# A change to a kernel

A Trainium2 kernel in Tile for eight cores. Each change is traced through the code before it is run; then its result is given, and at the end why.

## The inputs

From the reference program:

~~~python
kernel_name = 'mk_decoder_postln_d1_seqx_r4_7e9924'
~~~

The reference program's inputs, by name, type and shape, before any split over the cores:

~~~text
x: bfloat16 [4, 1024, 256]
ctx_1024: bfloat16 [4, 77, 256]
L0_attn_w_q: bfloat16 [256, 256]
L0_attn_w_k: bfloat16 [256, 256]
L0_attn_w_v: bfloat16 [256, 256]
L0_attn_w_o: bfloat16 [256, 256]
L0_xattn_Wq: bfloat16 [256, 256]
L0_xattn_bq: bfloat16 [256]
L0_xattn_Wk: bfloat16 [256, 256]
L0_xattn_bk: bfloat16 [256]
L0_xattn_Wv: bfloat16 [256, 256]
L0_xattn_bv: bfloat16 [256]
L0_ffn_gate_w: bfloat16 [256, 8]
L0_ffn_gate_b: bfloat16 [8]
L0_ffn_w1: bfloat16 [8, 256, 1024]
L0_ffn_b1: bfloat16 [8, 1024]
L0_ffn_w2: bfloat16 [8, 1024, 256]
L0_ffn_b2: bfloat16 [8, 256]
~~~

## The kernel

This version passes the check below. Parts that the changes do not touch are left out, as marked.

~~~python
import concourse.bass as bass
import concourse.tile as tile
from concourse import mybir
from concourse.masks import make_identity
F32 = mybir.dt.float32
F16 = mybir.dt.float16
BF = mybir.dt.bfloat16
I32 = mybir.dt.int32
ACT = mybir.ActivationFunctionType
ALU = mybir.AluOpType
AX = mybir.AxisListType
ET = mybir.EngineType
# ... lines 13 to 15 left out
def kernel(tc, ins, outs):
    nc = tc.nc
    V, S, T, G = nc.vector, nc.scalar, nc.tensor, nc.gpsimd
    pid = nc.sync.partition_id()
    half = pid % 2
    cst = tc.alloc_tile_pool(name="cst", bufs=1)
    wk = tc.alloc_tile_pool(name="wk", bufs=2)
    ps = tc.alloc_tile_pool(name="ps", bufs=2, space=bass.MemoryType.PSUM)
    def sb(shape, dt, name, tag=None):
        return cst.tile(shape, dt, name=name, tag=tag or name)
    x = ins["x"]
    xs = sb([128, 8, 256], BF, "xs")
    raw = {}
    def ldw(key, nm, eng):
        raw[key] = sb([128, 2, 256], BF, "w_" + key)
        eng.dma_start(out=raw[key][:], in_=ins[nm][:, :].rearrange("(t p) d -> p t d", p=128))
    ldw("q", "L0_attn_w_q", nc.scalar)
    ldw("k", "L0_attn_w_k", nc.scalar)
    nc.sync.dma_start(out=xs[:, 0:4, :], in_=x[0, bass.ds(half * 512, 512), :].rearrange("(p t) d -> p t d", p=128))
    nc.sync.dma_start(out=xs[:, 4:8, :], in_=x[0, bass.ds(512 - half * 512, 512), :].rearrange("(p t) d -> p t d", p=128))
    ldw("v", "L0_attn_w_v", nc.sync)
    ldw("o", "L0_attn_w_o", nc.sync)
    ctx = sb([77, 256], BF, "ctx")
    nc.sync.dma_start(out=ctx[:], in_=ins["ctx_1024"][0])
    for nm in ("Wq", "Wk", "Wv"):
        ldw("c" + nm, "L0_xattn_" + nm, nc.sync)
    bq = sb([128, 2, 1], BF, "bq")
    bk = sb([128, 2, 1], BF, "bk")
    bv = sb([1, 256], BF, "bv")
    gw = sb([128, 2, 8], BF, "gw")
    gb = sb([1, 8], BF, "gb")
    b2 = sb([8, 256], BF, "b2")
    w1 = sb([128, 8, 2, 1024], BF, "w1")
    w2 = sb([128, 8, 8, 256], BF, "w2")
    b1z = sb([128, 1024], BF, "b1z")
    sel = sb([128, 8, 256], BF, "sel")
    with nc.allow_non_contiguous_dma(reason="small"):
        nc.sync.dma_start(out=bq[:], in_=ins["L0_xattn_bq"][:].rearrange("(t p o) -> p t o", p=128, o=1))
        nc.sync.dma_start(out=bk[:], in_=ins["L0_xattn_bk"][:].rearrange("(t p o) -> p t o", p=128, o=1))
    nc.sync.dma_start(out=bv[:], in_=ins["L0_xattn_bv"][:].rearrange("(o d) -> o d", o=1))
    nc.sync.dma_start(out=gw[:], in_=ins["L0_ffn_gate_w"][:, :].rearrange("(t p) e -> p t e", p=128))
# ... lines 57 to 92 stand in the diff
    def xt(c, pro=False):
        p = ps.tile([128, 2, 4, 2, 128], BF, name="tpx", tag="sc") if pro else None
        for dh in range(2):
            q = p[:, dh, :, 0] if pro else ms([128, 4, 128], BF, "tpx")[:]
            for t in range(4):
                T.transpose(q[:, t, :], xs[:, 4 * c + t, dh * 128:(dh + 1) * 128], idb[:])
            o = xT[:, dh, c * 512:(c + 1) * 512].rearrange("p (t f) -> p t f", t=4)
            if dh == 0 or not pro:
                V.tensor_copy(o, q)
            else:
                S.activation(o, q, ACT.Copy)
    def wt(key):
        p = ms([128, 2, 2, 128], BF, "tpw")
        for dh in range(2):
            for ot in range(2):
                T.transpose(p[:, dh, ot, :], raw[key][:, ot, dh * 128:(dh + 1) * 128], idb[:])
        if key == "q":
            S.activation(wT[key][:, :, :, 0:16], p[:].rearrange("p a o (h d) -> p a (o h) d", d=16), ACT.Copy)
        elif key == "k":
            V.tensor_copy(wT[key][:, :, :, 0:16], p[:].rearrange("p a o (h d) -> p a (o h) d", d=16))
        else:
            V.tensor_copy(wT[key][:], p[:].rearrange("p a o d -> p a (o d)"))
    ksum = sb([128, 4], F32, "ksum")
    def wg(nm, g, dh):
        return wT[nm][:, dh, 4 * g:4 * g + 4, :].rearrange("p h d -> p (h d)")
    def proj_k(g, c, act=False):
        kp = ps.tile([128, 512], F32, name="kp", tag="avB", bufs=1) if act else ms([128, 512], F32, "kp")
        for dh in range(2):
            T.matmul(kp[:], lhsT=wg("k", g, dh), rhs=xT[:, dh, c * 512:(c + 1) * 512], start=dh == 0, stop=dh == 1)
        if c == 0:
            V.tensor_reduce(ksum[:, g:g + 1], kp[:, 0:256], axis=AX.X, op=ALU.add, apply_absolute_value=True)
        if act:
            S.activation(KT[:, g, c * 512:(c + 1) * 512], kp[:], ACT.Identity, bias=one16[:])
        else:
            V.tensor_scalar(KT[:, g, c * 512:(c + 1) * 512], kp[:], one16[:], None, op0=ALU.add)
    qps = {}
    def proj_q1(g, act=False):
        qp = ps.tile([128, 512], F32, name="qp", tag="avA", bufs=1) if act else ms([128, 512], F32, "qp")
        for dh in range(2):
            T.matmul(qp[:], lhsT=wg("q", g, dh), rhs=xT[:, dh, 0:512], start=dh == 0, stop=False, skip_group_check=True)
        aq = wk.tile([128, 512], F16, name="aq")
        if act:
            S.activation(aq[:], qp[:], ACT.Abs)
        else:
            V.tensor_copy(aq[:], qp[:])
            aqi = aq[:].bitcast(mybir.dt.uint16)
            V.tensor_single_scalar(aqi, aqi, 0x7FFF, op=ALU.bitwise_and)
        qps[g] = qp, aq
    def proj_q2(g, act=False):
        qp, aq = qps.pop(g)
        bl = wk.tile([128, 128], F16, name="bl")
        V.tensor_scalar(bl[:], blk[:], ksum[:, g:g + 1], -2.0 / 256.0, op0=ALU.mult, op1=ALU.mult)
        T.matmul(qp[:], lhsT=bl[:], rhs=aq[:], start=False, stop=True, skip_group_check=True)
        if act:
            for cs in (slice(0, 256), slice(256, 512)):
                V.tensor_scalar(Qz[:, g, 0, cs], qp[:, cs], mk[:, 0:1], None, op0=ALU.mult)
                S.activation(Qz[:, g, 1, cs], qp[:, cs], ACT.Copy, scale=mk[:, 1:2])
        else:
# ... lines 151 to 157 stand in the diff
            for dh in range(2):
                T.matmul(vp[:, k2, :], lhsT=xT[:, dh, (kt + k2) * 128:(kt + k2 + 1) * 128], rhs=wT["v"][:, dh, :],
                         start=dh == 0, stop=dh == 1)
        V.tensor_copy(VA[:, kt:kt + 2, :, 0:16], vp[:].rearrange("p k (h d) -> p k h d", d=16))
    ctxT = sb([128, 2, 77], BF, "ctxT")
    bkf = sb([128, 2, 1], F32, "bkf")
    K2T = sb([128, 2, 77], F16, "K2T")
    V2 = sb([77, 256], F16, "V2")
    GT = sb([128, 2, 77], F16, "GT")
    gbr = sb([1, 77], F16, "gbr")
    idh = sb([128, 128], F16, "idh")
    iotaf = sb([128, 128], F32, "iotaf")
    iob = sb([128, 128], BF, "iob")
# ... lines 171 to 192 stand in the diff
                T.transpose(p[:, g, :], wo[:, ot, 4 * g:4 * g + 4, :].rearrange("p h d -> p (h d)"), idb[:])
            V.tensor_copy(woT[:, :, ot * 128:(ot + 1) * 128], p[:])
            yield
    def context():
        wt("cWq")
        p = ms([128, 2, 128], BF, "tpc")
        for dh in range(2):
            T.transpose(p[:, dh, 0:77], ctx[:, dh * 128:(dh + 1) * 128], idb[:77, :77])
        V.tensor_copy(ctxT[:], p[:, :, 0:77])
        yield
        p = ms([128, 2, 77], F32, "k2p")
        for oh in range(2):
            for dh in range(2):
                T.matmul(p[:, oh, :], lhsT=raw["cWk"][:, dh, oh * 128:(oh + 1) * 128], rhs=ctxT[:, dh, :],
                         start=dh == 0, stop=dh == 1)
        for oh in range(2):
            V.tensor_scalar(K2T[:, oh, :], p[:, oh, :], bkf[:, oh, :], None, op0=ALU.add)
        yield
        p = ms([77, 256], F32, "v2p")
        for dh in range(2):
            T.matmul(p[:], lhsT=ctxT[:, dh, :], rhs=raw["cWv"][:, dh, :], start=dh == 0, stop=False)
        T.matmul(p[:], lhsT=ones[:, :77], rhs=bv[:], start=False, stop=True)
        V.tensor_copy(V2[:], p[:])
        yield
        p = ms([128, 2, 77], F32, "gp")
        for dh in range(2):
            for oh in range(2):
                T.matmul(p[:, dh, :], lhsT=wT["cWq"][:, oh, dh * 128:(dh + 1) * 128], rhs=K2T[:, oh, :],
                         start=oh == 0, stop=oh == 1)
        V.tensor_copy(GT[:], p[:])
        p = ms([1, 77], F32, "gbp")
        for oh in range(2):
            T.matmul(p[:], lhsT=bq[:, oh, :], rhs=K2T[:, oh, :], start=oh == 0, stop=oh == 1)
        V.tensor_copy(gbr[:], p[:])
        yield
    CH = [(0, 256), (256, 128), (384, 128)]
    AO = sb([128, 4, 512], F16, "AO")
    RL = sb([128, 4, 16], F32, "RL")
# ... lines 231 to 242 stand in the diff
                for j in range(4):
                    for r in range(2):
                        T.matmul(av[r][32 * j:32 * j + 32, :], lhsT=VA[64 * r:64 * r + 64, kt, 4 * g + j, :],
                                 rhs=P[64 * r:64 * r + 64, j // 2, k, j % 2, :], start=kt == 0, stop=kt == 7,
# ... lines 247 to 254 stand in the diff
                V.reciprocal(rr, lb[:, 16::32])
                V.transpose(lb[:], rr.unsqueeze(2).broadcast_to([128, nq // 32, 32]))
                G.tensor_tensor(AO[:, g, q0:q0 + nq], s[:], lb[:], op=ALU.mult)
        for c, (q0, nq) in enumerate(CH):
            nk = 256 // nq
            for g in range(4):
                for i in range(8 // nk):
                    sc = ps.tile([128, 2, nk, 2, nq], F32, name="sc", tag="sc")
                    for k in range(nk):
                        kt = nk * i + k
                        for cc in range(4):
                            for r in range(2):
                                T.matmul(sc[32 * cc:32 * cc + 32, r, k],
                                         lhsT=KT[64 * r:64 * r + 64, g, kt * 128 + 32 * cc:kt * 128 + 32 * cc + 32],
                                         rhs=Qz[64 * r:64 * r + 64, g, :, q0:q0 + nq], start=True, stop=True,
                                         skip_group_check=True, tile_position=(64 * r, 32 * cc))
# ... lines 271 to 289 stand in the diff
            V.bn_stats(st[:], y3[:, t, :])
            V.bn_aggr(mv[:, t, :], st[:])
        ve = wk.tile([128, nt], F32, name="ve" + nm)
# ... lines 293 to 298 stand in the diff
        p = ms([128, 2, nt, 128], F16, "tpa")
        for dh in range(2):
            for t in range(nt):
                T.transpose(p[:, dh, t, :], src[:, t, dh * 128:(dh + 1) * 128], idh[:])
        V.tensor_copy(dst[:], p[:].rearrange("p a t f -> p a (t f)"))
    st = {}
    def chain(c):
# ... lines 306 to 322 stand in the diff
        sp = ms([128, nt, 77], F32, "sp")
        for t in range(nt):
            for dh in range(2):
                T.matmul(sp[:, t, :], lhsT=x1T[:, dh, t * 128:(t + 1) * 128], rhs=GT[:, dh, :], start=dh == 0, stop=False)
            T.matmul(sp[:, t, :], lhsT=ones[:], rhs=gbr[:], start=False, stop=True)
        mx = wk.tile([128, nt], F32, name="mx")
        V.tensor_reduce(mx[:], sp[:], axis=AX.X, op=ALU.max)
        nm = wk.tile([128, nt], F32, name="nm")
        V.tensor_scalar_mul(nm[:], mx[:], -1.0 / 16.0)
        A = wk.tile([128, nt, 77], F16, name="A")
        sm = wk.tile([128, nt], F32, name="sm")
        for t in range(nt):
            S.activation(A[:, t, :], sp[:, t, :], ACT.Exp, bias=nm[:, t:t + 1], scale=1.0 / 16.0, accum_out=sm[:, t:t + 1])
        rc = wk.tile([128, nt], F32, name="rc")
        V.reciprocal(rc[:], sm[:])
        yield 0.13 * nt, 1.4 if fast[0] else 2.0
        p = ms([77, nt, 128], F16, "tA")
        for t in range(nt):
            T.transpose(p[:, t, :], A[:, t, :], idh[:])
        AT = wk.tile([77, nt, 128], F16, name="AT")
        V.tensor_copy(AT[:], p[:])
        yield 0.07 * nt, 0.8
# ... lines 345 to 356 stand in the diff
        lp = ms([128, nt, 8], F32, "lp")
        for t in range(nt):
            for dh in range(2):
                T.matmul(lp[:, t, :], lhsT=x2T[:, dh, t * 128:(t + 1) * 128], rhs=gw[:, dh, :], start=dh == 0, stop=False)
            T.matmul(lp[:, t, :], lhsT=ones[:], rhs=gb[:], start=False, stop=True)
        lg = wk.tile([128, nt, 8], F32, name="lg")
        V.tensor_copy(lg[:], lp[:])
        m8 = wk.tile([128, nt, 8], F32, name="m8")
        for t in range(nt):
            V.max(m8[:, t, :], lg[:, t, :])
        mask = wk.tile([128, nt, 8], BF, name="mask")
        V.tensor_tensor(mask[:], lg[:], m8[:, :, 1:2].broadcast_to([128, nt, 8]), op=ALU.is_ge)
        yield 0.12 * nt, 1.1
        pc = ms([128, 2, nt, 8], F32, "pc")
        mf = mask[:].rearrange("p t e -> p (t e)")
        T.matmul(pc[:, 0].rearrange("p t e -> p (t e)"), lhsT=triu[:], rhs=mf, start=True, stop=True)
# ... lines 373 to 397 stand in the diff
            cnti[0:1, 0:8], engines=(ET.PE, ET.DVE, ET.Activation), min_val=1, max_val=128,
            skip_runtime_bounds_check_because="counts of 128 tokens clamped to at least 1")
        def shapes(eng, mults):
            one = eng.to_reg(1)
            consts = {k: eng.to_reg(k) for k in sorted({m for m in mults if m > 1} | {128})}
            spec = [(regs[e], m) for e in range(8) for m in mults]
            handles = []
            for q in range(0, len(spec), 4):
                part = spec[q:q + 4]
                rg = [eng.shape_register(16 * (c % 2) + q + i) for i in range(len(part))]
                eng.move_shape(rg, [[(one, n), (consts[128], consts[m]) if m > 1 else (one, one), (one, one), (one, one)]
                                    for n, m in part])
                handles += rg
            return {(e, m): handles[len(mults) * e + i] for e in range(8) for i, m in enumerate(mults)}
# ... lines 412 to 429 stand in the diff
        def ev(e, on_act, m, out, in_, relu=False):
            if on_act and fast[0]:
                r = hS[e, m]
                S.activation(out.shape_from_register(r), in_.shape_from_register(r), ACT.Relu if relu else ACT.Copy)
            else:
                r = hV[e, m]
                o, i = out.shape_from_register(r), in_.shape_from_register(r)
                if relu:
                    V.tensor_scalar(o, i, 0.0, None, op0=ALU.max)
                else:
                    V.tensor_copy(o, i)
        def flat(a):
            return a.rearrange("p a t s -> p (a t) s")
        def gather(e):
            xg = ms([128, 2, nt, 128], F32, "xg")
            r1 = hT[e, 1]
            for dh in range(2):
                for t in range(nt):
                    T.matmul(xg[:, dh, t, :].shape_from_register(r1), lhsT=x2s[c][:, t, dh * 128:(dh + 1) * 128],
                             rhs=OH[:, t, e, :].shape_from_register(r1), start=True, stop=True)
            xgs[e] = wk.tile([128, 2, nt, 128], BF, name="xgs")
            ev(e, False, 2 * nt, flat(xgs[e][:]), flat(xg[:]))
        def up_bank(e, hw, f0, n):
            r2 = hT[e, nt]
            for f in range(n):
                fc = f0 + f
                for dh in range(2):
                    T.matmul(hw[:, f].shape_from_register(r2) if nt == 2 else hw[:, f, 0].shape_from_register(r2),
# ... lines 458 to 461 left out
                T.matmul(hw[:, f].shape_from_register(r2) if nt == 2 else hw[:, f, 0].shape_from_register(r2),
                         lhsT=b1z[:, fc * 128:(fc + 1) * 128],
                         rhs=(se if nt == 2 else se[:, 0]).shape_from_register(r2), start=False, stop=True)
        def up(e):
            hh[e] = wk.tile([128, 8, nt, 128], BF, name="h")
            if fast[0]:
                n = 2 * per
                for i in range(8 // n):
                    hw = ps.tile([128, n, nt, 128], F32, name="hw", tag="sc")
                    up_bank(e, hw, n * i, n)
                    ev(e, (e + i) % 2 == 1 if nt == 1 else i == 1, 8, flat(hh[e][:, n * i:n * i + n]), flat(hw[:]), True)
                    yield
            else:
                for i in range(8 // per):
                    hw = ms([128, per, nt, 128], F32, "hp")
                    up_bank(e, hw, per * i, per)
                    ev(e, False, 4, flat(hh[e][:, per * i:per * i + per]), flat(hw[:]), True)
                    if i % 2 == 1:
                        yield
        def down(e):
            r2 = hT[e, nt]
            yT = ms([128, 2, nt, 128], F32, "yT")
            for q in range(2):
                for dh in range(2):
                    for fc in range(4 * q, 4 * q + 4):
                        T.matmul((yT[:, dh] if nt == 2 else yT[:, dh, 0]).shape_from_register(r2),
                                 lhsT=w2[:, e, fc, dh * 128:(dh + 1) * 128],
                                 rhs=(hh[e][:, fc] if nt == 2 else hh[e][:, fc, 0]).shape_from_register(r2),
                                 start=q == 0 and dh == 0 and fc == 0, stop=q == 1 and fc == 7, skip_group_check=True)
# ... lines 491 to 498 stand in the diff
                for dh in range(2):
                    T.transpose(yp[:, t, dh * 128:(dh + 1) * 128], yts[e][:, dh, t, :], idb[:])
            if fast[0]:
                S.activation(ysb[:, e, 0:nt], yp[:], ACT.Copy)
            else:
                V.tensor_copy(ysb[:, e, 0:nt], yp[:])
            todo.append(e)
        def scatter(limit):
            if not acc:
                acc.append(ps.tile([128, nt, 256], F32, name="acc", tag="avA", bufs=1) if fast[0]
                           else ms([128, nt, 256], F32, "acc"))
                for t in range(nt):
                    T.matmul(acc[0][:, t, :], lhsT=c8s[:, t, :], rhs=b2[:], start=t == 0, stop=False, skip_group_check=True)
            for _ in range(min(limit, len(todo))):
                e = todo.pop(0)
                for t in range(nt):
# ... lines 515 to 603 stand in the diff
                                           repeat="R p f -> S p R f")
            cc.wait_inc(recv, 16, acquire=[every[c][:]])
        of = outs[0][:, :, :].rearrange("b (h p t) d -> p (b h) t d", p=128, h=2)
        for r in range(0, 8, 4):
# ... lines 608 to 654 stand in the diff
                break
            used = step()
            if used is None:
                now[0] = max(now[0], min(s[2] for s in eligible()))
            else:
                now[0] += used
        assert not live
    for p_ in (ps, wk, cst):
        p_.release()
~~~

## The check

Each version is built for the chip and then run in the instruction-level simulator with its race detector on. The run must end, and the outputs must be finite and agree with the reference within bounds. A version can fail by a data race, a semaphore race, a deadlock, NaN or inf, wrong values, a read of memory that it has not written, or a refusal by the build. The simulator fills memory that was never written with NaN and refuses most reads of bytes that still belong to an earlier tile. Tile gives a tile its slot at its first write; tiles of one tag take their slots in the order in which the code first writes them, while other ready work may be reordered; a deadlock over slots is found when the kernel is built.

## Change 1, to the kernel above

~~~diff
--- before.py
+++ after.py
@@ -57,36 +57,41 @@
     nc.sync.dma_start(out=gb[:], in_=ins["L0_ffn_gate_b"][:].rearrange("(o d) -> o d", o=1))
     nc.sync.dma_start(out=b2[:], in_=ins["L0_ffn_b2"][:, :])
     idb = sb([128, 128], BF, "idb")
-    make_identity(nc, idb[:])
     KT = sb([128, 4, 1024], F16, "KT")
     Qz = sb([128, 4, 2, 512], F16, "Qz")
     VA = sb([128, 8, 16, 32], F16, "VA")
-    G.memset(VA[:].rearrange("p a b c -> p (a b c)").bitcast(F32), 0.0)
-    G.memset(VA[:, :, :, 16:17], 1.0)
     mk = sb([128, 2], F32, "mk")
-    for a in range(2):
-        for r in range(4):
-            V.memset(mk[32 * r:32 * r + 32, a:a + 1], 1.0 if r % 2 == a else 0.0)
     wT = {}
     for nm in ("q", "k"):
         wT[nm] = sb([128, 2, 16, 32], BF, "wT_" + nm)
-        V.memset(wT[nm][:].rearrange("p a b c -> p (a b c)").bitcast(F32), 0.0)
     for nm in ("v", "cWq"):
         wT[nm] = sb([128, 2, 256], BF, "wT_" + nm)
     wo = sb([128, 2, 16, 32], BF, "wo")
     woT = sb([128, 4, 256], BF, "woT")
     blk = sb([128, 128], F32, "blk")
-    V.memset(blk[:], 0.0)
-    for j in range(4):
-        V.memset(blk[32 * j:32 * j + 32, 32 * j + 16:32 * j + 17], 1.0)
     ones = sb([1, 128], BF, "ones")
-    V.memset(ones[:], 1.0)
     one16 = sb([128, 1], F32, "one16")
-    V.tensor_reduce(one16[:], idb[:, 16:128:32], axis=AX.X, op=ALU.add)
     onesb = sb([128, 128], BF, "onesb")
-    V.memset(onesb[:], 1.0)
     mhalf = sb([128, 2], F32, "mhalf")
-    V.memset(mhalf[:], -0.5)
+    zer = sb([128, 256], BF, "zer")
+    def early_consts():
+        make_identity(nc, idb[:])
+        G.memset(VA[:].rearrange("p a b c -> p (a b c)"), 1.0)
+        V.memset(zer[:], 0.0)
+        for nm in ("q", "k"):
+            V.memset(wT[nm][:].rearrange("p a b c -> p (a b c)").bitcast(F32), 0.0)
+        for c in range(2):
+            for r in range(4):
+                V.memset(mk[32 * r:32 * r + 32, c:c + 1], 1.0 if r % 2 == c else 0.0)
+        V.memset(blk[:], 0.0)
+        for j in range(4):
+            V.memset(blk[32 * j:32 * j + 32, 32 * j + 16:32 * j + 17], 1.0)
+        V.memset(ones[:], 1.0)
+        V.memset(onesb[:], 1.0)
+        V.memset(mhalf[:], -0.5)
+        V.tensor_reduce(one16[:], idb[:, 16:128:32], axis=AX.X, op=ALU.add)
+    def warm(dst, n, start=False):
+        T.matmul(dst, lhsT=zer[:, 0:128], rhs=zer[:, 0:n], start=start, stop=True, skip_group_check=True)
     def ms(shape, dt, name):
         return ps.tile(shape, dt, name=name, tag="ms")
     xT = sb([128, 2, 1024], BF, "xT", "early")
@@ -151,7 +156,7 @@
             qt = wk.tile([128, 512], F16, name="qt")
             V.tensor_copy(qt[:], qp[:])
             V.tensor_scalar(Qz[:, g, 0, :], qt[:], mk[:, 0:1], None, op0=ALU.mult)
-            V.tensor_scalar(Qz[:, g, 1, :], qt[:], mk[:, 1:2], None, op0=ALU.mult)
+            G.tensor_scalar(Qz[:, g, 1, :], qt[:], mk[:, 1:2], None, op0=ALU.mult)
     def proj_v(kt):
         vp = ms([128, 2, 256], F32, "vp")
         for k2 in range(2):
@@ -171,22 +176,22 @@
     pidx = sb([128, 1], F32, "pidx")
     triu = sb([128, 128], BF, "triu")
     yb = [sb([128, 512], BF, "yb%d" % i) for i in range(2)]
-    def late_consts():
-        V.tensor_copy(idh[:], idb[:])
+    def pool_consts():
         G.iota(iotaf[:], [[1, 128]], base=0, channel_multiplier=0, allow_small_or_imprecise_dtypes=True)
         G.iota(pidx[:], [[0, 1]], base=0, channel_multiplier=1, allow_small_or_imprecise_dtypes=True)
         G.tensor_copy(iob[:], iotaf[:])
-        V.tensor_scalar(triu[:], iotaf[:], pidx[:], None, op0=ALU.is_gt)
+        G.memset(wo[:].rearrange("p a b c -> p (a b c)").bitcast(F32), 0.0)
         G.memset(b1z[:], 0.0)
         nc.sync.dma_start(out=b1z[0:8, :], in_=ins["L0_ffn_b1"][:, :])
         for i in range(2):
             G.memset(yb[i][:], 0.0)
         G.tensor_copy(sel[:], idb[:, 0:8].unsqueeze(2).broadcast_to([128, 8, 256]))
+        G.tensor_copy(wo[:, :, :, 0:16], raw["o"][:].rearrange("p t (h d) -> p t h d", d=16))
         G.tensor_copy(bkf[:], bk[:])
+    def late_consts():
+        V.tensor_copy(idh[:], idb[:])
+        V.tensor_scalar(triu[:], iotaf[:], pidx[:], None, op0=ALU.is_gt)
     def out_weights():
-        G.memset(wo[:].rearrange("p a b c -> p (a b c)").bitcast(F32), 0.0)
-        G.tensor_copy(wo[:, :, :, 0:16], raw["o"][:].rearrange("p t (h d) -> p t h d", d=16))
-        yield
         for ot in range(2):
             p = ms([128, 4, 128], BF, "tpo")
             for g in range(4):
@@ -231,12 +236,14 @@
     def attention():
         pend = []
         cur = {}
+        count = 0
         def run_av(q):
             c, g, i, P = q
             q0, nq = CH[c]
             nk = 256 // nq
             if i == 0:
-                cur["av"] = [ps.tile([128, nq], F32, name="av%d" % r, tag="av" + "AB"[r], bufs=1) for r in range(2)]
+                cur["t"] = [ps.tile([128, 512], F32, name="av%d" % r, tag="av" + "AB"[r], bufs=1) for r in range(2)]
+                cur["av"] = [t[:, 0:nq] for t in cur["t"]]
             av = cur["av"]
             for k in range(nk):
                 kt = nk * i + k
@@ -247,8 +254,8 @@
                                  skip_group_check=True, tile_position=(64 * r, 32 * j))
             if kt == 7:
                 s = wk.tile([128, nq], F32, name="avs")
-                V.tensor_copy(s[:], av[0][:])
-                V.tensor_tensor(s[:], s[:], av[1][:], op=ALU.add)
+                V.tensor_copy(s[:], av[0])
+                V.tensor_tensor(s[:], s[:], av[1], op=ALU.add)
                 lb = wk.tile([128, nq], F32, name="avl")
                 V.transpose(lb[:], s[:])
                 rr = RL[:, g, q0 // 32:(q0 + nq) // 32]
@@ -271,19 +278,22 @@
                     P = wk.tile([128, 2, nk, 2, nq], BF, name="P", bufs=3)
                     S.activation(P[:], sc[:], ACT.Exp, scale=0.25)
                     pend.append((c, g, i, P))
+                    count += 1
+                    if count % 2:
+                        continue
                     ended = None
-                    if len(pend) > 2:
+                    while len(pend) > 2:
                         q = pend.pop(0)
                         run_av(q)
                         if q[1] == 3 and (q[2] + 1) * (256 // CH[q[0]][1]) == 8:
                             ended = q[0]
-                    yield ended
+                    yield ended, (lambda n: warm(cur["t"][0][:, 256:256 + n], n)) if "t" in cur else None
         for q in pend:
             run_av(q)
-        yield len(CH) - 1
+        yield len(CH) - 1, None
     x2s = [sb([128, n // 128, 256], F16, "x2s%d" % c) for c, (_, n) in enumerate(CH)]
     res = [sb([128, n // 128, 256], BF, "res%d" % c) for c, (_, n) in enumerate(CH)]
-    def norm(nt, y3, nm, dst):
+    def norm_a(nt, y3, nm):
         mv = wk.tile([128, nt, 2], F32, name="mv" + nm)
         for t in range(nt):
             st = wk.tile([128, 6], F32, name="st" + nm)
@@ -293,6 +303,9 @@
         V.tensor_scalar_add(ve[:], mv[:, :, 1], 1e-5)
         rs = wk.tile([128, nt], F32, name="rs" + nm)
         G.tensor_tensor(rs[:], ve[:], mhalf[:, 0:nt], op=ALU.pow)
+        return mv, rs
+    def norm_b(nt, y3, mr, dst):
+        mv, rs = mr
         for t in range(nt):
             V.tensor_scalar(dst[:, t, :], y3[:, t, :], mv[:, t, 0:1], rs[:, t:t + 1], op0=ALU.subtract, op1=ALU.mult)
     def transp(nt, src, dst):
@@ -306,17 +319,19 @@
         q0, nq = CH[c]
         nt = nq // 128
         t0 = q0 // 128
-        k = 0.55 + 0.225 * nt
+        l1 = 1.4 + 0.85 * nt
         p = ms([128, nt, 256], F32, "op")
         for t in range(nt):
             for g in range(4):
                 T.matmul(p[:, t, :], lhsT=AO[:, g, q0 + t * 128:q0 + (t + 1) * 128], rhs=woT[:, g, :],
                          start=g == 0, stop=g == 3)
-        y = wk.tile([128, nt, 256], F32, name="y", tag="y", bufs=1)
+        y = wk.tile([128, nt, 256], F32, name="y", tag="y%d" % nt, bufs=5 - 2 * nt)
         V.tensor_tensor(y[:], p[:], xs[:, t0:t0 + nt, :], op=ALU.add)
         x1h = wk.tile([128, nt, 256], F16, name="x1h")
-        norm(nt, y, "1", x1h)
-        yield 0.25 * nt, 4.3 * k
+        mr = norm_a(nt, y, "1")
+        yield 0.27 * nt, l1
+        norm_b(nt, y, mr, x1h)
+        yield 0.0, 0.3 + 0.33 * nt
         x1T = wk.tile([128, 2, nq], F16, name="x1T")
         transp(nt, x1h, x1T)
         yield 0.15 * nt, 0.9
@@ -345,12 +360,14 @@
         p = ms([128, nt, 256], F32, "xp")
         for t in range(nt):
             T.matmul(p[:, t, :], lhsT=AT[:, t, :], rhs=V2[:], start=True, stop=True)
-        y2 = wk.tile([128, nt, 256], F32, name="y2", tag="y", bufs=1)
+        y2 = wk.tile([128, nt, 256], F32, name="y2", tag="y%d" % nt, bufs=5 - 2 * nt)
         for t in range(nt):
             V.scalar_tensor_tensor(y2[:, t, :], p[:, t, :], rc[:, t:t + 1], x1h[:, t, :], op0=ALU.mult, op1=ALU.add)
         x2h = x2s[c]
-        norm(nt, y2, "2", x2h)
-        yield 0.13 * nt, 4.3 * k
+        mr = norm_a(nt, y2, "2")
+        yield 0.13 * nt, l1
+        norm_b(nt, y2, mr, x2h)
+        yield 0.0, 0.3 + 0.33 * nt
         x2T = wk.tile([128, 2, nq], F16, name="x2T")
         transp(nt, x2h, x2T)
         yield 0.15 * nt, 0.9
@@ -373,25 +390,38 @@
         T.matmul(pc[:, 1].rearrange("p t e -> p (t e)"), lhsT=onesb[:], rhs=mf, start=True, stop=True)
         cnt = wk.tile([1, 8], F32, name="cnt")
         V.tensor_reduce(cnt[:], pc[0:1, 1].rearrange("p t e -> p e t"), axis=AX.X, op=ALU.max)
-        cnti = wk.tile([1, 8], I32, name="cnti")
+        cnti = wk.tile([1, 8], I32, name="cnti", bufs=4)
         V.tensor_single_scalar(cnti[:], cnt[:], 1.0, op=ALU.max)
         pos = wk.tile([128, nt, 8], F32, name="pos")
         V.scalar_tensor_tensor(pos[:], pc[:, 0], 1.0, mask[:], op0=ALU.add, op1=ALU.mult)
         V.tensor_scalar_add(pos[:], pos[:], -1.0)
         OH = wk.tile([128, nt, 8, 128], BF, name="OH", tag="OH%d" % nt, bufs=3 - nt)
-        for e in range(8):
-            for t in range(nt):
-                V.tensor_scalar(OH[:, t, e, :], iob[:], pos[:, t, e:e + 1], None, op0=ALU.is_equal)
         lm = wk.tile([128, nt, 8], F32, name="lm")
         V.tensor_tensor(lm[:], lg[:], m8[:, :, 0:1].broadcast_to([128, nt, 8]), op=ALU.subtract)
         ex = wk.tile([128, nt, 8], F32, name="ex")
         S.activation(ex[:], lm[:], ACT.Exp)
-        st[c] = OH, cnti, mask, ex
-        yield 0.07, 0.5 + 1.3 * nt
+        for e in range(8):
+            for t in range(nt):
+                V.tensor_scalar(OH[:, t, e, :], iob[:], pos[:, t, e:e + 1], None, op0=ALU.is_equal)
+            if (e + 1) * nt % 4 == 0 and e < 7:
+                yield 0.07 if (e + 1) * nt == 4 else 0.0, 0.65
+        em = wk.tile([128, nt, 8], F32, name="em")
+        V.tensor_tensor(em[:], ex[:], mask[:], op=ALU.mult)
+        es = wk.tile([128, nt], F32, name="es")
+        V.tensor_reduce(es[:], em[:], axis=AX.X, op=ALU.add)
+        er = wk.tile([128, nt, 1], F32, name="er")
+        V.reciprocal(er[:, :, 0], es[:])
+        TW = wk.tile([128, nt, 8, 2], BF, name="TW", bufs=4)
+        G.tensor_copy(TW[:, :, :, 0], pidx[:].unsqueeze(2).broadcast_to([128, nt, 8]))
+        V.tensor_tensor(TW[:, :, :, 1], em[:], er[:].broadcast_to([128, nt, 8]), op=ALU.mult)
+        C8 = wk.tile([128, nt, 8], BF, name="C8", bufs=4)
+        V.tensor_copy(C8[:], TW[:, :, :, 1])
+        st[c] = OH, cnti, TW, C8
+        yield 0.0, 0.8
     fast = [False]
     ysb = sb([128, 8, 2, 256], BF, "ysb")
     def moe(c):
-        OH, cnti, mask, ex = st.pop(c)
+        OH, cnti, TW, C8 = st.pop(c)
         nt = CH[c][1] // 128
         per = 4 // nt
         _, regs = nc.values_load_multi_w_load_instructions(
@@ -412,18 +442,8 @@
         hT = shapes(T, sorted({1, nt}))
         hV = shapes(V, [2 * nt, 8] if nt == 2 or fast[0] else [2, 4])
         hS = shapes(S, [2 * nt, 8]) if nt == 2 or fast[0] else None
-        em = wk.tile([128, nt, 8], F32, name="em")
-        V.tensor_tensor(em[:], ex[:], mask[:], op=ALU.mult)
-        es = wk.tile([128, nt], F32, name="es")
-        V.tensor_reduce(es[:], em[:], axis=AX.X, op=ALU.add)
-        er = wk.tile([128, nt, 1], F32, name="er")
-        V.reciprocal(er[:, :, 0], es[:])
-        TW = wk.tile([128, nt, 8, 2], BF, name="TW")
-        V.tensor_tensor(TW[:, :, :, 1], em[:], er[:].broadcast_to([128, nt, 8]), op=ALU.mult)
-        G.tensor_copy(TW[:, :, :, 0], pidx[:].unsqueeze(2).broadcast_to([128, nt, 8]))
-        C8 = wk.tile([128, nt, 8], BF, name="C8")
-        V.tensor_copy(C8[:], TW[:, :, :, 1])
         tws = wk.tile([128, nt, 8, 2], F32, name="tws")
+        twe = wk.tile([128, 8, nt, 2], F32, name="twe")
         CT = wk.tile([128, nt, 8, 128], BF, name="CT", bufs=1)
         c8s = wk.tile([8, nt, 128], BF, name="c8s")
         xgs, hh, yts, acc, todo = {}, {}, {}, [], []
@@ -491,8 +511,9 @@
             yts[e] = yb[e % 2][:, 0:nt * 256].rearrange("p (a t s) -> p a t s", a=2, t=nt)
             ev(e, True, 2 * nt, flat(yts[e]), flat(yT[:]))
         def weights(e):
+            V.tensor_copy(twe[:, e], tws[:, :, e, :])
             for t in range(nt):
-                G.tensor_scalar(CT[:, t, e, :], iob[:], tws[:, t, e, 0:1], tws[:, t, e, 1:2], op0=ALU.is_equal, op1=ALU.mult)
+                G.tensor_scalar(CT[:, t, e, :], iob[:], twe[:, e, t, 0:1], twe[:, e, t, 1:2], op0=ALU.is_equal, op1=ALU.mult)
         def turn(e):
             yp = (ps.tile([128, nt, 256], BF, name="yp", tag="avB", bufs=1) if fast[0] else ms([128, nt, 256], BF, "yp"))
             for t in range(nt):
@@ -515,89 +536,67 @@
                     T.matmul(acc[0][:, t, :], lhsT=CT[:, t, e, :], rhs=ysb[:, e, t, :], start=False, stop=True,
                              skip_group_check=True)
         gather(0)
-        yield 0.1, 0.5
         tw = ms([128, nt, 8, 2], F32, "twp")
         for t in range(nt):
             for e in range(8):
                 T.matmul(tw[:, t, e, :], lhsT=OH[:, t, e, :], rhs=TW[:, t, e, :], start=True, stop=True)
         V.tensor_copy(tws[:], tw[:])
+        yield 0.3, 0.3
         p = ms([8, nt, 128], BF, "c8t")
         for t in range(nt):
             T.transpose(p[:, t, :], C8[:, t, :], idb[:])
         V.tensor_copy(c8s[:], p[:])
-        yield 0.25 * nt, 0.3
-        u = 0.3 + 0.12 * nt
-        for e in range(8):
-            for i, _ in enumerate(up(e)):
-                if i == 0:
-                    if e > 0:
-                        turn(e - 1)
-                    weights(e)
-                    if nt == 2:
-                        yield u, 0.1
+        u = 0.2 + 0.15 * nt
+        for e in range(10):
             if e < 7:
                 gather(e + 1)
-            if fast[0] and e > 0:
-                scatter(8)
-            yield u, 0.2
-            down(e)
-            yield u, 0.2
-        turn(7)
+            if e < 8:
+                weights(e)
+                for _ in up(e):
+                    yield u, 0.1
+            if 1 <= e < 9:
+                down(e - 1)
+            if 2 <= e:
+                turn(e - 2)
+            if fast[0] and e > 2:
+                scatter(len(todo) - 1)
+            yield u, 0.1
         while todo:
-            yield 0.3, 0.3
             scatter(2)
-        y3 = wk.tile([128, nt, 256], F32, name="y3", tag="y", bufs=1)
+            yield 0.2, 0.3
+        y3 = wk.tile([128, nt, 256], F32, name="y3", tag="y%d" % nt, bufs=5 - 2 * nt)
         V.tensor_tensor(y3[:], acc[0][:], x2s[c][:], op=ALU.add)
-        norm(nt, y3, "3", res[c])
+        mr = norm_a(nt, y3, "3")
+        yield 0.0, l3[nt]
+        norm_b(nt, y3, mr, res[c])
+        yield 0.0, 0.0
         share(c)
+    l3 = {1: 1.9, 2: 2.8}
     def load_moe():
         for e in range(8):
             nc.sync.dma_start(out=w1[:, e], in_=ins["L0_ffn_w1"][e].rearrange("(t p) f -> p t f", p=128))
             nc.sync.dma_start(out=w2[:, e], in_=ins["L0_ffn_w2"][e].rearrange("(t p) d -> p t d", p=128))
     def side_a():
-        proj_v(0)
-        yield 0.3, 0.6
-        xt(1)
-        yield 0.3, 0.6
-        proj_k(0, 1)
-        yield 0.3, 0.6
-        proj_v(2)
-        yield 0.3, 0.6
-        proj_q1(1)
-        yield 0.3, 0.6
-        proj_v(4)
-        yield 0.3, 0.6
-        proj_k(1, 0)
-        yield 0.3, 0.6
-        proj_q2(1)
-        proj_v(6)
-        yield 0.3, 0.6
-        late_consts()
-        yield 0.0, 0.9
-        proj_k(1, 1)
-        yield 0.3, 0.6
         ow = out_weights()
-        for g in (2, 3):
-            proj_q1(g)
-            yield 0.3, 0.6
-            proj_k(g, 0)
-            yield 0.3, 0.6
-            proj_q2(g)
-            yield 0.3, 0.6
-            proj_k(g, 1)
-            yield 0.3, 1.9
-            next(ow, None)
-            next(ow, None)
-            yield 0.3, 1.0
-        for _ in ow:
-            yield 0.3, 0.6
-        for _ in context():
-            yield 0.3, 0.6
+        cx = context()
+        seq = [(lambda: proj_k(0, 1), 0.53), (lambda: proj_v(2), 0.53),
+               (lambda: proj_q1(1), 0.53), (lambda: proj_k(1, 0), 0.53),
+               (lambda: proj_v(4), 0.53), (lambda: proj_q2(1), 0.3),
+               (lambda: proj_v(6), 0.53), (lambda: proj_k(1, 1), 0.53)]
+        seq += [(lambda: proj_q1(2), 0.53), (late_consts, 0.0), (lambda: next(ow), 0.3),
+                (lambda: proj_k(2, 0), 0.53), (lambda: proj_q2(2), 0.3),
+                (lambda: proj_k(2, 1), 0.53), (lambda: next(ow), 0.3),
+                (lambda: proj_q1(3), 0.53), (lambda: next(cx), 0.4),
+                (lambda: proj_k(3, 0), 0.53), (lambda: proj_q2(3), 0.3),
+                (lambda: proj_k(3, 1), 0.53), (lambda: next(cx), 0.1), (lambda: next(cx), 0.3), (lambda: next(cx), 0.3)]
+        for f, c in seq:
+            f()
+            yield c, 0.0
     every = {}
     def share(c):
         nt = CH[c][1] // 128
         t0 = CH[c][0] // 128
-        every[c] = sb([128, 8, nt * 256], BF, "every%d" % c, "early" if c == 1 else None)
+        every[c] = sb([128, 8, nt * 256], BF, "every%d" % c, ("KT", "early", "Qz")[c])
         with tc.collective(replica_groups=[list(range(8))], shared_outs=[every[c][:]], sems=1) as cc:
             (recv,) = cc.sems
             cc.remote_dma_broadcast_einops(every[c][:], res[c][:].rearrange("p t d -> p (t d)"), remote_sem=recv,
@@ -608,47 +607,60 @@
             nc.sync.dma_start(out=of[:, r:r + 4, t0:t0 + nt, :],
                               in_=every[c][:, r:r + 4, :].rearrange("p r (t d) -> p r t d", t=nt))
     load_moe()
+    now = [0.0]
+    live = []
+    def start(key, gen, lag=0.0):
+        live.append([key, gen, now[0] + lag])
+        live.sort(key=lambda s: s[0])
+    def eligible():
+        moes = [s for s in live if s[0][0] == 2][:1]
+        return [s for s in live if s[0][0] != 2] + moes
+    def step(left=9.9):
+        for s in eligible():
+            if s[2] <= now[0]:
+                got = next(s[1], None)
+                if got is None:
+                    live.remove(s)
+                    if s[0][0] == 1:
+                        start((2, s[0][1]), moe(s[0][1]))
+                    return 0.0
+                s[2] = now[0] + got[0] + got[1]
+                return got[0]
+        return None
     with tc.manual_schedule(engines={ET.PE, ET.Activation, ET.DVE}):
-        wt("q")
-        wt("k")
-        xt(0, True)
-        proj_q1(0, True)
-        proj_k(0, 0, True)
-        wt("v")
-        proj_q2(0, True)
-        now = [0.0]
-        live = []
-        def start(key, gen, lag=0.0):
-            live.append([key, gen, now[0] + lag])
-            live.sort(key=lambda s: s[0])
-        def eligible():
-            moes = [s for s in live if s[0][0] == 2][:1]
-            return [s for s in live if s[0][0] != 2] + moes
-        def step():
-            for s in eligible():
-                if s[2] <= now[0]:
-                    got = next(s[1], None)
-                    if got is None:
-                        live.remove(s)
-                        if s[0][0] == 1:
-                            start((2, s[0][1]), moe(s[0][1]))
-                        return 0.0
-                    s[2] = now[0] + got[0] + got[1]
-                    return got[0]
-            return None
-        start((0, 0), side_a())
-        for ended in attention():
-            if ended is not None:
-                start((1, ended), chain(ended), 2.6 if ended < 2 else 1.5)
-            used = 0.0
-            for _ in range(3):
-                got = step()
-                if got is None:
-                    break
-                used += got
-                if got > 0.0:
-                    break
-            now[0] += max(0.96, 0.42 + (0.19 if used else 0.0) + used)
+        with tc.manual_schedule(engines={ET.Pool}):
+            early_consts()
+            pool_consts()
+            wp = ms([128, 256], F32, "wp")
+            for i in range(12):
+                warm(wp[:], 256, True)
+            wt("q")
+            wt("k")
+            xt(0, True)
+            proj_q1(0, True)
+            proj_k(0, 0, True)
+            wt("v")
+            xt(1)
+            proj_q2(0, True)
+            proj_v(0)
+            start((0, 0), side_a())
+            for ended, filler in attention():
+                if ended is not None:
+                    start((1, ended), chain(ended), 2.6 if ended < len(CH) - 1 else 1.5)
+                used = 0.0
+                t0 = now[0]
+                for _ in range(20):
+                    got = step()
+                    if got is None or used + got > 1.0:
+                        used += got or 0.0
+                        break
+                    used += got
+                    now[0] += got
+                    if used > 0.55:
+                        break
+                if used < 0.15 and filler:
+                    filler(256)
+                now[0] = t0 + max(1.91, 0.98 + used)
         fast[0] = True
         for _ in range(1000):
             if not live:
~~~

### Trace

Step 1. Inventory, in diff order.
- Constants move into `early_consts`; VA is filled with 1.0; new `zer` (512 B) and `warm`.
- `proj_q2` puts one product on Pool.
- `late_consts` is split; the `wo` fill moves to `pool_consts`; `out_weights` loses its first yield.
- av tiles become [128,512], with columns 256 and up for fillers; attention yields every second tile.
- `norm` splits into `norm_a`/`norm_b`; tag "y" becomes "y1" (3 slots) and "y2" (1).
- OH building gains yields; TW and C8 move to the chain, bufs=4.
- `moe` becomes a three-stage pipeline; new `twe`.
- `side_a` becomes a list; `every` uses tags KT, early, Qz.
- The driver has a new budget and a nested Pool manual schedule.

Step 2. VA all ones. `proj_v` writes columns 0:16 afterwards, so 16..31 stay 1. av rows 32j+16..31 all hold the sum l. `V.reciprocal(rr, lb[:, 16::32])` still takes row 16. AO rows 17..31 become about 1 where they were 0. Do they leak into the output? `G.memset(wo..., 0.0)` followed by a copy into `0:16` leaves woT rows 32j+16..31 zero, so each adds 1·0.

Step 3. Moved constants. DVE order: zer, wT, mk, blk, ones, then `one16` from `idb`, made earlier by `make_identity`. iotaf and pidx are written in `pool_consts`, before `triu` in `late_consts`. raw["o"] and bk come from DMAs issued above. The b1z memset precedes its DMA in the code, so Tile orders them. Every new reader has a writer before it.

Step 4. Does attention meet KT, Qz or VA before its producer in code order? Before the loop: q and k of group 0 with c=0, `xt(1)`, `proj_v(0)`. Yield 1 (count 2, sc of kt 0,1): `proj_k(0,1)` 0.53, then `proj_v(2)`; 1.06 exceeds 1.0, so it breaks after running it. Yield 2 follows av of kt 0,1: `proj_q1(1)`, `proj_k(1,0)`. Yield 3 follows sc kt 4,5 and av kt 2,3: `proj_v(4)`, `proj_q2(1)`. Yield 4 follows av kt 4,5: `proj_v(6)`, `proj_k(1,1)`. Yield 5 has sc of group 1 and av kt 6,7, all produced.
Yields 5 to 7: `proj_q1(2)`, `late_consts`, first `ow`; `proj_k(2,0)`, `proj_q2(2)`; `proj_k(2,1)`, second `ow`. Group 2 begins at count 17, after yield 8. Yields 8 to 11: `proj_q1(3)`, cx; `proj_k(3,0)`, `proj_q2(3)`; `proj_k(3,1)`, cx; cx, cx. Group 3 begins at count 25, after yield 12. `ow` has two yields and two nexts; `context` has four and four.
The chain of c=0 starts at count 34, after GT, V2, gbr and woT exist. Each `proj_q2(g)` follows `proj_k(g,0)`, which writes its ksum.

Step 5. ms slots while qp waits. For g=3 tpw, tpc and kp pass between `proj_q1` and `proj_q2`. qp holds one of two slots; each of the others is copied out by DVE before the next needs the remaining slot. No cycle.

Step 6. P has bufs=3, yet pend reaches four: two left over plus two appended before any pop. Does exp 4 deadlock? exp 4 on ACT waits for P1's release, after `run_av` of item 1 on PE. PE order is sc 3, sc 4, `run_av` 1. sc 4 needs the sc slot freed by exp 2, and `run_av` 1 needs only P1, VA and av. PE does not wait for exp 4 before `run_av` 1, so ACT stalls and then resumes.

Step 7. Fillers. `warm(cur["t"][0][:, 256:256 + n], n)` has start=False into the bank where av[0] accumulates in columns 0:nq, nq at most 256. The Trainium skill's PSUM page says a `first_mm` clears the bank's bits on the quadrants written and a later matmul sets only its own columns. The four j matmuls at kt 0 clear all four quadrants, so the first filler overwrites with zero and later ones add zero. The columns are disjoint and bits of 0:nq are untouched. Nothing reads 256 and up. Against DVE's read of av[0], Tile's same-bank tracking orders the filler. qp held avA earlier and is finished by `proj_q2(0)`; acc takes avA only in fast mode, after the last filler. Row tiles: the filler spans all 128 rows, including the 64 rows of the r=0 matmuls, so it is not a disjoint row tile running beside them; the page's warning about different row tiles is closest here, and a small doubt stays.

Step 8. Pool operand: `G.tensor_scalar(Qz..., qt[:], mk[:, 1:2], ...)` is all SBUF. `weights` reads twe and iob in SBUF; twe[:, e] is copied from tws just before. The Trainium skill bars GpSimd from PSUM, and no operand here is in PSUM.

Step 9. Norm split. y for nt=2 has one slot; c=0 writes y, y2, y3 in turn, each read by its `norm_b` or earlier reader before the next. nt=1 has three. mv and rs have two slots and are held over one yield; chains 0 and 1 are about 15 units apart, and only one moe is live.

Step 10. TW, C8, OH. For nt=2 yields fall after e=1,3,5, for nt=1 after e=3. em, es, er precede TW. Chains 1 and 2 may wait together behind moe 0: OH1 has two slots, TW and C8 four.

Step 11. moe pipeline. e=0: gather 1, up 0. e=1: gather 2, up 1, down 0. e=2: gather 3, up 2, down 1, turn 0. e=8: down 7, turn 6; e=9: turn 7. At most two h tiles live, since up(e+2) follows down(e). xgs likewise. yb: down(e) rewrites yb[e%2] one trip after turn(e-2). CT's weights(e) precedes scatter of e. c8s is written before any scatter. Fast turning on inside moe 0 is covered, since hV has 4 and 8 for nt=2 and hS exists.

Step 12. `every`. every0 is 8·512·2 = 8192 B, equal to KT; every1 4096 B, equal to xT; every2 4096 B in Qz's 8192 B. Could a peer write while KT is still read here? Moe 0 at roughly 0.5 per step over ten experts ends after attention c=2, so KT's reads precede share(0) in code, and `shared_outs=[every[c][:]]` declares the buffer for the collective's ready signals. "early" already worked so.

Step 13. Driver. Zero-cost steps are bounded by 20 per yield. `l3` and `start` are defined before use. Program order on four engines gives no crossing wait found above. Pool's manual block ends before the fast section's collectives. How the builder treats a nested manual schedule is not printed.

Step 14. No fault survives. The riskiest new access is the filler in the live av bank, closed by `zer` being zero and by disjoint columns after kt 0's start; next is the fourth P, closed by PE's order in step 6. The forecast is that this version passes.

Verdict before the run: it passes the check (chance of passing: 73 in 100).

### Result

The version passed the check.

## Why change 1 passed

A near version deadlocked:

~~~text
concourse.bass_interp.DeadlockException: Deadlock detected!
Tile TW_3166 (needed by I-3167, InstTensorCopy from kernel.py::413) is waiting for a slot of tag 'TW' (without tag= or offset=, a tile's tag is its name) of pool 'wk' (bufs=2); all of that tag's slots are held by TW_2477, TW_2819.
Tile y_1968 (needed by I-1969, InstTensorTensor from kernel.py::327) is waiting for a slot of tag 'y' (without tag= or offset=, a tile's tag is its name) of pool 'wk' (bufs=1); all of that tag's slots are held by y2_1871.
If the tiles on a line above must be live at the same time, raise bufs= for their tag or give some of them another tag.
[cut]
~~~

From that version to this one (the hunks that bear on the fault; 3 others are left out):

~~~diff
--- before.py
+++ after.py
@@ -324,5 +326,5 @@
                 T.matmul(p[:, t, :], lhsT=AO[:, g, q0 + t * 128:q0 + (t + 1) * 128], rhs=woT[:, g, :],
                          start=g == 0, stop=g == 3)
-        y = wk.tile([128, nt, 256], F32, name="y", tag="y", bufs=1)
+        y = wk.tile([128, nt, 256], F32, name="y", tag="y%d" % nt, bufs=5 - 2 * nt)
         V.tensor_tensor(y[:], p[:], xs[:, t0:t0 + nt, :], op=ALU.add)
         x1h = wk.tile([128, nt, 256], F16, name="x1h")
@@ -359,5 +361,5 @@
         for t in range(nt):
             T.matmul(p[:, t, :], lhsT=AT[:, t, :], rhs=V2[:], start=True, stop=True)
-        y2 = wk.tile([128, nt, 256], F32, name="y2", tag="y", bufs=1)
+        y2 = wk.tile([128, nt, 256], F32, name="y2", tag="y%d" % nt, bufs=5 - 2 * nt)
         for t in range(nt):
             V.scalar_tensor_tensor(y2[:, t, :], p[:, t, :], rc[:, t:t + 1], x1h[:, t, :], op0=ALU.mult, op1=ALU.add)
@@ -410,8 +412,8 @@
         er = wk.tile([128, nt, 1], F32, name="er")
         V.reciprocal(er[:, :, 0], es[:])
-        TW = wk.tile([128, nt, 8, 2], BF, name="TW")
+        TW = wk.tile([128, nt, 8, 2], BF, name="TW", bufs=4)
         G.tensor_copy(TW[:, :, :, 0], pidx[:].unsqueeze(2).broadcast_to([128, nt, 8]))
         V.tensor_tensor(TW[:, :, :, 1], em[:], er[:].broadcast_to([128, nt, 8]), op=ALU.mult)
-        C8 = wk.tile([128, nt, 8], BF, name="C8")
+        C8 = wk.tile([128, nt, 8], BF, name="C8", bufs=4)
         V.tensor_copy(C8[:], TW[:, :, :, 1])
         st[c] = OH, cnti, TW, C8
@@ -563,5 +565,5 @@
             scatter(2)
             yield 0.2, 0.3
-        y3 = wk.tile([128, nt, 256], F32, name="y3", tag="y", bufs=1)
+        y3 = wk.tile([128, nt, 256], F32, name="y3", tag="y%d" % nt, bufs=5 - 2 * nt)
         V.tensor_tensor(y3[:], acc[0][:], x2s[c][:], op=ALU.add)
         mr = norm_a(nt, y3, "3")
~~~

The weakest place is `norm_a`/`norm_b`. After `norm_a` on `y2` the chain yields, and `norm_b(nt, y2, mr, x2h)` reads `y2` only on a later step. Another chain can put its `V.tensor_tensor(y[:], ...)` in between. PE, Activation and DVE run in written order under `tc.manual_schedule`, so with one slot that write waits for a reader queued behind it on DVE.

The near version had this: `tag="y", bufs=1`, and its message says `y_1968` waits while `y2_1871` holds the slot. The owners are likely chain 1 and chain 0, since the three TW ids are all higher.

This version uses `tag="y%d" % nt, bufs=5 - 2 * nt`. Chain 0 (nt=2) has its own slot, and its y, y2 and y3 follow one another. Chains 1 and 2 share three slots, and each holds at most one y tile at a time.

The message also lists `TW_3166` with TW at two slots. TW's last readers are the `tw` matmuls in `moe`, after the chain's own copy into C8, so three chains can each hold one; `bufs=4` covers them. Whether two TW slots alone would block, or only followed from the y cycle, is not run. The rule, that a first write needs a free slot and queued order must be able to free it, comes from the message and the code.

The trace in hindsight. Step 9 decided it: separate y tags, with one slot for nt=2 and three for nt=1. Step 10 adds TW and C8 at four.

Step 9 says "only one moe is live"; `live` can list several, and only `eligible()` lets one run. Step 12 says "over ten experts"; there are eight experts, and `range(10)` makes ten trips.

The recounts hold otherwise: chain 0 starts at count 34, chain 1 eight yields later (at least 15.28), and `every0` and KT are 8192 B each.

The pass settles, for the checker, the nested manual schedule left open in step 13 and the fourth P of step 6. It does not settle the row-tile doubt of step 7 for the chip. Several steps leaned on left-out lines only for surroundings.

To carry over. When a tile's write and its last read are split across a yield under a manual schedule, check every tag that other generators share for a later first write queued ahead of that read, and count the generators that can hold it at once.
